# A change to a kernel

A Trainium2 kernel in raw Bass. Each change is traced through the code before it is run; then its result is given, and at the end why.

## The inputs

From the reference program:

~~~python
kernel_name = 'mk_decoder_preln_d1_seqx_r8_8889a7'
~~~

The reference program's inputs, by name, type and shape:

~~~text
x: float32 [8, 256, 256]
ctx_2048: float32 [8, 1601, 256]
L0_attn_Wq: float32 [256, 2048]
L0_attn_Wk: float32 [256, 512]
L0_attn_Wv: float32 [256, 512]
L0_attn_Wo: float32 [2048, 256]
L0_xattn_q_w: float32 [256, 256]
L0_xattn_q_b: float32 [256]
L0_xattn_k_w: float32 [256, 256]
L0_xattn_k_b: float32 [256]
L0_xattn_v_w: float32 [256, 256]
L0_xattn_v_b: float32 [256]
L0_xattn_k_img_w: float32 [256, 256]
L0_xattn_k_img_b: float32 [256]
L0_xattn_v_img_w: float32 [256, 256]
L0_xattn_v_img_b: float32 [256]
L0_xattn_o_w: float32 [256, 256]
L0_xattn_o_b: float32 [256]
L0_xattn_norm_q_w: float32 [256]
L0_xattn_norm_k_w: float32 [256]
L0_xattn_norm_k_img_w: float32 [256]
L0_ffn_Wr: float32 [256, 8]
L0_ffn_Wg: float32 [8, 256, 256]
L0_ffn_Wu: float32 [8, 256, 256]
L0_ffn_Wd: float32 [8, 256, 256]
~~~

## The kernel

This version passes the check below. Parts that the changes do not touch are left out, as marked.

~~~python
import concourse.bass as bass
from concourse import mybir
from contextlib import ExitStack
F32 = mybir.dt.float32
BF16 = mybir.dt.bfloat16
I32 = mybir.dt.int32
ALU = mybir.AluOpType
ACT = mybir.ActivationFunctionType
X_AXIS = mybir.AxisListType.X
P = 128
B, S, D = 8, 256, 256
NT = B * S // P
FT = D // P
LN_EPS, RMS_EPS = 1e-5, 1e-6
HQ, HKV, HD, WIN = 16, 4, 128, 64
NBLK = S // WIN
NSTEP = NBLK * 2
P_RING = 4
NH, XD = 16, 16
N_TXT, N_IMG = 1344, 257
NKEY = N_TXT + N_IMG
KT_TILES = -(-NKEY // P)
LAST = NKEY - (KT_TILES - 1) * P
MIX = N_TXT // P
HALF = N_TXT - MIX * P
NG = 4
XSTEP = NG * KT_TILES
PARTS = [(0, 0), (0, 1), (1, 0), (1, 1), (0, 2), (2, 0), (1, 2)]
KROWS = 16 * len(PARTS)
MAXN = N_TXT // 3
MAX_CHUNKS = [(0, MAXN), (MAXN, MAXN), (2 * MAXN, MAXN), (N_TXT, N_IMG)]
UNITS = 4 * 2 * len(MAX_CHUNKS)
XP_RING = 4
CHUNKS = [(0, 2), (2, 4), (4, 6), (6, 8), (8, 10), (10, 11), (11, 13)]
NCH = len(CHUNKS)
MAX_WINDOWS = [(0, 11), (11, 23), (23, 35), (37, 49)]
K_STEPS = (20, 21, 22, 24, 25, 27, 29)
RMS_OPS = 12
VW = XD + 1
E, F = 8, 256
TG = 4
def kinds_of(t):
    return [(0, 0, P)] if t < MIX else [(0, 0, HALF), (1, HALF, P)] if t == MIX else [(1, 0, key_count(t))]
def chunk_of(t):
    return next((j, t - t0) for j, (t0, t1) in enumerate(CHUNKS) if t0 <= t < t1)
def v_slots(t):
    return (t,) if t < MIX else (MIX, MIX + 1) if t == MIX else (t + 1,)
def key_count(t):
    return LAST if t == KT_TILES - 1 else P
CONTEXT_EVENTS = [e for j, (t0, t1) in enumerate(CHUNKS) for e in [("ct", j)] + [("kv", t) for t in range(t0, t1)]]
EARLY = 9
def early_events():
    return [("xT", 2), ("q", 2)] + [(k, 2, i) for k, i in CONTEXT_EVENTS[:EARLY]]
def squares(e):
    return [("sq", e[1], t) for t in ((KT_TILES, KT_TILES + 1) if e[0] == "q" else (e[2],))]
def with_squares(events):
    return [x for e in events for x in [e] + (squares(e) if e[0] in ("q", "kv") else [])]
def attention_events(tail, prep, early):
    mid = {s: [] for s in range(XSTEP)}
    end = {s: [] for s in range(XSTEP)}
    late = {s: [] for s in range(XSTEP)}
    used = set()
    def use(s, e):
        mid[s] += [e]
        used.add(s)
    def context_event(s, e):
        end[s] += [e]
        if e[0] in ("q", "kv"):
            (mid[s + 1] if s + 1 < XSTEP else end[s]).extend(squares(e))
    def free_step(s):
        while s in used:
            s += 1
        used.add(s)
        return s
    if tail:
        use(2, ("otr", -1, 3))
        use(4, ("atr", -1))
        use(6, ("oproj", -1))
    for hg in range(NG - 1):
        use(KT_TILES * (hg + 1) + 2, ("otr", 0, hg))
    for hg, (s0, s1) in enumerate(MAX_WINDOWS[:NG - 1 + prep]):
        for u in range(UNITS):
            s, part = divmod(u * (s1 - s0) * 3 // UNITS, 3)
            (mid, end, late)[part][s0 + s] += [("mx", hg + 1, u)]
        late[s1 - 1] += [("mred", hg + 1)]
        end[s1] += [("mpost", hg + 1)]
        used.add(s1)
    if prep:
        at = 0
        for k, i in CONTEXT_EVENTS[EARLY:]:
            at = free_step(at)
            context_event(at, (k, 1, i))
        for k in range(RMS_OPS):
            end[at + 1 + k // 6] += [("rms", k)]
        at += 1 + RMS_OPS // 6
        end[at - 1] += [("sc", 0), ("sc", 1)]
        use(at + 1, ("qt",))
        mid[at + 2] += [("k2", 0)]
        end[at + 3] += [("qp", 0)]
        assert at + 1 < K_STEPS[0]
        for j, at in enumerate(K_STEPS):
            end[at - 2] += [("sc", j + 1)] if j else []
            assert at not in used
            use(at, ("kt", j))
            mid[at + 1] += [("k2", j + 1)]
        end[at + 1] += [("kq", 0)]
        end[at + 3] += [("ctx",)]
        end[MAX_WINDOWS[2][1]] += [("kq", 1)]
        end[3 * KT_TILES + 1] += [("kq", 2)]
    if early:
        at = MAX_WINDOWS[2][1] + 1
        end[at - 2] += [("ln", 2)]
        for e in early_events():
            at = free_step(max(at, 3 * KT_TILES + 3) if e[0] == "ct" else at)
            context_event(at, e)
    ev = []
    for s in range(XSTEP):
        hg, t = divmod(s, KT_TILES)
        ev.append(("st", s))
        ev += mid[s]
        if s:
            ev.append(("pv", 0, s - 1))
        elif tail:
            ev.append(("pv", -1, XSTEP - 1))
        if s == 0:
            ev += [("vc", 0, KT_TILES - 2), ("vc", 0, KT_TILES - 1)]
        if t == 0 and (hg or tail):
            ev.append(("oev", 0, hg - 1) if hg else ("oev", -1, NG - 1))
        if prep and s - 3 * KT_TILES - 2 >= 0:
            ev.append(("vc", 1, s - 3 * KT_TILES - 2))
        ev += end[s] + late[s]
    if prep:
        ev.append(("kq", 3))
    return ev
def first_events():
    ev = [("ctx0",), ("ln", 1)] + with_squares([("xT", 1), ("q", 1)] + [(k, 1, i) for k, i in CONTEXT_EVENTS])
    ev += [("vc", 1, t) for t in range(KT_TILES - 2)]
    ev += [("rms", k) for k in range(RMS_OPS)] + [("sc", j) for j in range(NCH + 1)] + [("qt",)]
    for j in range(NCH):
        ev += [("kt", j), ("k2", j)]
    ev += [("k2", NCH), ("qp", 0), ("kq", 0), ("ctx",)] + [("kq", g) for g in range(1, NG)] + [("ln", 2)]
    early = with_squares(early_events())
    for u in range(UNITS):
        ev.append(("mx", NG, u))
        if u % 2 and early:
            ev.append(early.pop(0))
    return ev + early + [("mred", NG), ("mpost", NG)]
def last_events():
    return [("pv", -1, XSTEP - 1), ("oev", -1, NG - 1), ("otr", -1, NG - 1), ("atr", -1), ("oproj", -1)]
MISC = ("xT", "q", "ct", "kv", "qt", "kt", "mpost", "otr", "atr", "oproj")
TURNS = {
    "first": first_events(),
    "head": attention_events(tail=False, prep=True, early=True),
    "body": attention_events(tail=True, prep=True, early=True),
    "near": attention_events(tail=True, prep=True, early=False),
    "foot": attention_events(tail=True, prep=False, early=False),
    "last": last_events(),
}
MISC_COUNT = {k: sum(e[0] in MISC for e in v) for k, v in TURNS.items()}
def numbered(turn, b):
    base = 0
    for name, count in (("first", 1), ("head", 1), ("body", B - 3), ("near", 1), ("foot", 1), ("last", 1)):
        if name == turn:
            break
        base += MISC_COUNT[name] * count
    if turn == "body":
        base += (b - 1) * MISC_COUNT["body"]
    n = 0
    out, place = [], {}
    for e in TURNS[turn]:
        out.append((e, base + n))
        if e[0] in MISC:
            place[e] = base + n
            n += 1
    return out, place
def decoder_layer(nc, a, out):
    ctx = ExitStack()
    with ctx:
        def sb(name, shape, dt=F32, stack=ctx):
            return stack.enter_context(nc.sbuf_tensor(name, shape, dt))
        def sem(name):
            return ctx.enter_context(nc.semaphore(name))
        X = sb("X", [P, NT, D])
        ident = sb("ident", [P, P])
        identb = sb("identb", [P, P], BF16)
        stats = sb("stats", [P, NT, 6])
        meanvar = sb("meanvar", [P, NT, 2])
        rstd = sb("rstd", [P, NT])
        newton_v = sb("newton_v", [P, NT])
        newton_t = sb("newton_t", [P, NT])
        newton_i = sb("newton_i", [P, NT], I32)
        newton_y = sb("newton_y", [P, NT], I32)
        pair = [ctx.enter_context(nc.psum_tensor(f"pair{i}", [P, 2, 512], F32)) for i in range(2)]
        bank = [ctx.enter_context(nc.psum_tensor(f"bank{i}", [P, 512], F32)) for i in range(4)]
        with ExitStack() as sa:
            XT = sb("XT", [P, FT, B * S], stack=sa)
            XN = sb("XN", [P, NT, D], stack=sa)
            wq = sb("wq", [P, FT, HQ * HD], stack=sa)
            wk = sb("wk", [P, FT, HKV * HD], stack=sa)
            wv = sb("wv", [P, FT, HKV * HD], stack=sa)
            wo = sb("wo", [P, HQ, D], stack=sa)
            QT = sb("QT", [P, NBLK, HQ, WIN], stack=sa)
            KT = sb("KT", [P, HKV, S], stack=sa)
            VT = sb("VT", [P, HKV, S], stack=sa)
            V = sb("V", [P, 3, HKV * HD], stack=sa)
            PA = sb("PA", [P, P_RING, 512], stack=sa)
            PT = sb("PT", [P, 2, 512], stack=sa)
            OT = sb("OT", [P, HQ, S], stack=sa)
            maskf = sb("maskf", [P, 3, P], stack=sa)
            mask = sb("mask", [P, 3, 4, P], BF16, stack=sa)
            rowmax = sb("rowmax", [P, P_RING, 4], stack=sa)
            negmax = sb("negmax", [P, P_RING, 4], stack=sa)
            rowsum = sb("rowsum", [P, P_RING, 4], stack=sa)
            rowinv = sb("rowinv", [P, P_RING, 4], stack=sa)
        with ExitStack() as sbk:
            xq_w = sb("xq_w", [P, FT, D], stack=sbk)
            xkv_w = [sb(f"xkv_w{i}", [P, FT, 2 * D], stack=sbk) for i in range(2)]
            xo_w = sb("xo_w", [P, FT, D], stack=sbk)
            xq_b = sb("xq_b", [P, D], stack=sbk)
            xkv_b = [sb(f"xkv_b{i}", [P, 2 * D], stack=sbk) for i in range(2)]
            xo_b = sb("xo_b", [P, D], stack=sbk)
            norm_w = sb("norm_w", [P, 3, FT], stack=sbk)
            kv = sb("kv", [P, KT_TILES, 2 * D], stack=sbk)
            ctxk = kv[:, :, 0:D]
            Vn = kv[:, :, D:2 * D]
            xn = sb("xn", [P, FT, D], stack=sbk)
            xT = sb("xT", [P, FT, S], stack=sbk)
            qraw = xn
            ctxT = sb("ctxT", [P, 2, FT, 2 * P], stack=sbk)
            Vc = sb("Vc", [P, KT_TILES + 1, NH, VW], stack=sbk)
            kw = sb("kw", [P, 2, FT, 2 * P], stack=sbk)
            kp = sb("kp", [P, 3, FT, NKEY], BF16, stack=sbk)
            qw = sb("qw", [P, FT, S], stack=sbk)
            qp = sb("qp", [P, 3, FT, S], BF16, stack=sbk)
            KS = sb("KS", [P, NG, 4, NKEY], BF16, stack=sbk)
            QS = sb("QS", [P, NG, 4, S], BF16, stack=sbk)
            PX = sb("PX", [P, XP_RING, 2, 512], stack=sbk)
            kindf = PX[0:2, :, :, :].rearrange("p a b n -> p (a b n)")[:, 0:NKEY]
            kind = kp[0:2, 0, 0, :]
            Osb = sb("Osb", [P, 2, S], stack=sbk)
            attn = sb("attn", [P, 2, D], stack=sbk)
            attnT = sb("attnT", [P, FT, S], stack=sbk)
            junk = sb("junk", [P, D], stack=sbk)
            oproj = sb("oproj", [P, 2, D], stack=sbk)
            sumsq = sb("sumsq", [P, KT_TILES + 2], stack=sbk)
            kq_rstd = sb("kq_rstd", [P, KT_TILES + 2], stack=sbk)
            xmax = sb("xmax", [P, 2, 4, 4], stack=sbk)
            m8 = sb("m8", [P, 2, 2, 4], stack=sbk)
            mneg = sb("mneg", [P, 2, 8], stack=sbk)
            mT = sb("mT", [8, S], BF16, stack=sbk)
            oinv = sb("oinv", [P, 2, 2, 4], stack=sbk)
            otmp = sb("otmp", [P, 2, 2, 64], stack=sbk)
        with ExitStack() as sc:
            XT3 = sb("XT3", [P, FT, B * S], stack=sc)
            XN3 = sb("XN3", [P, NT, D], stack=sc)
            wr = sb("wr", [P, FT, E], stack=sc)
            tri = sb("tri", [P, E, E], stack=sc)
            wg = sb("wg", [P, 2, FT, F], stack=sc)
            wu = sb("wu", [P, 2, FT, F], stack=sc)
            wd = sb("wd", [P, 2, FT, D], stack=sc)
            logit = sb("logit", [P, NT, E], stack=sc)
            prob = sb("prob", [P, NT, E], stack=sc)
            beats = sb("beats", [P, NT, E, E], stack=sc)
            ties = sb("ties", [P, NT, E, E], stack=sc)
            rank = sb("rank", [P, NT, E], stack=sc)
            gate = sb("gate", [P, NT, E], stack=sc)
            top = sb("top", [P, NT], stack=sc)
            topsum = sb("topsum", [P, NT], stack=sc)
            silu = sb("silu", [P, 2, 512], stack=sc)
            hT = sb("hT", [P, 2, FT, 512], stack=sc)
        chain = sem("chain")
        load_x = [sem(f"load_x{i}") for i in range(4)]
        load_const = sem("load_const")
        load_qkv = sem("load_qkv")
        load_o = sem("load_o")
        const_ready = sem("const_ready")
        xn_ready = sem("xn_ready")
        xt_made = sem("xt_made")
        xt_ready = sem("xt_ready")
        a_kv = sem("a_kv")
        a_kv_evac = sem("a_kv_evac")
        a_q = sem("a_q")
        a_q_evac = sem("a_q_evac")
        a_score = sem("a_score")
        a_negmax = sem("a_negmax")
        a_exp = sem("a_exp")
        a_norm = sem("a_norm")
        a_turned = sem("a_turned")
        a_pt = sem("a_pt")
        a_pv = sem("a_pv")
        a_o_evac = sem("a_o_evac")
        load_b = sem("load_b")
        zero_rows = sem("zero_rows")
        kind_ready = sem("kind_ready")
        kind_rows = sem("kind_rows")
        b_init = sem("b_init")
        ctx_loaded = sem("ctx_loaded")
        gone_ahead = sem("gone_ahead")
        misc_full = sem("misc_full")
        misc_free = sem("misc_free")
        b_xn = sem("b_xn")
        v_copied = sem("v_copied")
        sq_done = sem("sq_done")
        rms_step = sem("rms_step")
        scaled = sem("scaled")
        r1_done = sem("r1_done")
        k2_done = sem("k2_done")
        split_done = sem("split_done")
        kq_loaded = [sem(f"kq_loaded{g}") for g in range(NG)]
        smax_made = sem("smax_made")
        smax_done = sem("smax_done")
        mneg_ready = sem("mneg_ready")
        mT_ready = sem("mT_ready")
        m_rows = sem("m_rows")
        st_made = sem("st_made")
        exp_done = sem("exp_done")
        pv_done = sem("pv_done")
        o_evac = sem("o_evac")
        attn_part = sem("attn_part")
        x_added = sem("x_added")
        load_r = sem("load_r")
        load_w = [sem(f"load_w{i}") for i in range(2)]
        c_logit = sem("c_logit")
        c_shift = sem("c_shift")
        c_exp = sem("c_exp")
        c_gate = sem("c_gate")
        c_gu = sem("c_gu")
        c_silu = sem("c_silu")
# ... lines 329 to 332 left out
        A_KV_EVAC = 9
        A_KV = 7
        CTX_DMAS = 4
        KQ = 16 * 2 * len(PARTS)
# ... lines 337 to 339 left out
        def dve_link(eng):
            count = [0]
            def link(ins):
                count[0] += 1
                ins.then_inc(chain, 1)
                eng.wait_ge(chain, count[0])
            return link
# ... lines 347 to 360 left out
        def norm_stats(eng, loads=False):
            link = dve_link(eng)
            for t in range(NT):
                if loads and t % 4 == 0:
                    eng.wait_ge(load_x[t // 4], 16)
                ins = eng.bn_stats(stats[:, t, :], X[:, t, :])
# ... lines 367 to 373 left out
        def norm_rows(eng, dst):
            for t in range(NT):
                ins = eng.tensor_scalar(dst[:, t, :], X[:, t, :], meanvar[:, t, 0:1], rstd[:, t:t + 1],
                                        ALU.subtract, ALU.mult)
                if t % 2:
                    ins.then_inc(xn_ready, 1)
        @block.sync
        def _(sp):
# ... lines 382 to 390 left out
            def wt(name):
                return a[name].rearrange("(f p) n -> p f n", p=P)
# ... lines 393 to 407 left out
            def load_ctx(c):
                cc = c_[bass.ds(c, 1)].rearrange("o k d -> (o k) d")
                sp.dma_start(ctxk[:, 0:MIX, :],
                             cc[N_IMG:N_IMG + MIX * P, :].rearrange("(t p) d -> p t d", p=P)).then_inc(ctx_loaded, 16)
                sp.dma_start(ctxk[0:HALF, MIX, :], cc[N_IMG + MIX * P:NKEY, :]).then_inc(ctx_loaded, 16)
                sp.dma_start(ctxk[HALF:P, MIX, :], cc[0:P - HALF, :]).then_inc(ctx_loaded, 16)
                sp.dma_start(ctxk[:, MIX + 1, :], cc[P - HALF:2 * P - HALF, :]).then_inc(ctx_loaded, 16)
                sp.dma_start(ctxk[0:LAST, MIX + 2, :], cc[2 * P - HALF:N_IMG, :]).then_inc(ctx_loaded, 16)
            def turn(name, b):
                c = b + 1
                events, place = numbered(name, b)
                for e, n in events:
# ... lines 420 to 426 left out
                    elif e[0] in ("qp", "kq"):
# ... lines 428 to 436 left out
                        for i, (pk, pq) in enumerate(PARTS):
                            if e[0] == "kq":
                                sp.dma_start(KS[16 * i:16 * i + 16, g, :, :],
                                             kp[64 * r:64 * r + 64, pk, half, :]).then_inc(kq_loaded[g], 16)
                            if g or e[0] == "qp":
                                sp.dma_start(QS[16 * i:16 * i + 16, g, :, :],
                                             qp[64 * r:64 * r + 64, pq, half, :]).then_inc(kq_loaded[g], 16)
# ... lines 444 to 462 left out
            def load_expert(e, i):
                for w, n in ((wg, "L0_ffn_Wg"), (wu, "L0_ffn_Wu"), (wd, "L0_ffn_Wd")):
                    sp.dma_start(w[:, i, :, :],
                                 a[n][bass.ds(e, 1)].rearrange("o (f p) n -> p (o f) n", p=P)).then_inc(load_w[i], 16)
# ... lines 467 to 479 left out
        def _(pe):
            def turn_all(src, count0):
                for i in range(NT // 2):
                    pe.wait_ge(xn_ready, count0 + i + 1)
                    if count0 + i >= 2:
                        pe.wait_ge(xt_ready, count0 + i - 1)
                    for f in range(FT):
                        for u in range(2):
                            mm = pe.transpose(bank[i % 2][:, f * 256 + u * P:f * 256 + (u + 1) * P],
                                              src[:, 2 * i + u, f * P:(f + 1) * P], ident[:, :])
                    mm.then_inc(xt_made, 1)
# ... lines 491 to 496 left out
                def project(dst, w, head, ft_src):
                    for f in range(FT):
                        mm = pe.matmul(dst, w[:, f, head * HD:(head + 1) * HD], XT[:, f, bass.ds(ft_src, S)],
                                       start=(f == 0), stop=(f == FT - 1))
                    return mm
                def kv_heads(k):
                    w = wk if k < 2 else wv
                    pe.wait_ge(a_kv_evac, 1 + A_KV_EVAC * b + k)
                    for u in range(2):
                        mm = project(bank[3][:, u * S:(u + 1) * S], w, 2 * (k % 2) + u, b * S)
                    mm.then_inc(a_kv, 1)
                def q_heads(k):
                    pe.wait_ge(a_q_evac, 1 + 8 * b + k)
                    for u in range(2):
                        mm = project(bank[2][:, u * S:(u + 1) * S], wq, 2 * k + u, b * S)
                    mm.then_inc(a_q, 1)
                def v_turn(t):
                    pe.wait_ge(a_kv_evac, 1 + A_KV_EVAC * b + 4 + 2 * t)
                    for g in range(HKV):
                        mm = pe.transpose(bank[3][:, g * P:(g + 1) * P], VT[:, g, t * P:(t + 1) * P], ident[:, :])
                    mm.then_inc(a_kv, 1)
# ... lines 518 to 547 left out
                def turn_probs(i):
                    pe.wait_ge(a_norm, NSTEP * b + i + 1)
                    pe.wait_ge(a_pt, NSTEP * b + i + 1)
                    for q in range(4):
                        mm = pe.transpose(pair[1][:, i % 2, q * P:(q + 1) * P], PA[:, i % P_RING, q * P:(q + 1) * P],
                                          ident[:, :])
                    mm.then_inc(a_turned, 1)
                def values(i):
                    blk, j = divmod(i, 2)
                    if i == 0:
                        pe.wait_ge(a_kv_evac, 1 + A_KV_EVAC * b + 8)
                    pe.wait_ge(a_pt, 2 + NSTEP * b + i + 1)
                    pe.wait_ge(a_o_evac, NSTEP * b + i + 1)
                    for gg in range(2):
                        g = 2 * j + gg
                        mm = pe.matmul(bank[i % 2][:, gg * 256:(gg + 1) * 256], V[:, (0, 0, 2, 1)[blk], g * HD:(g + 1) * HD],
                                       PT[:, i % 2, gg * 256:(gg + 1) * 256], start=True, stop=True)
                    mm.then_inc(a_pv, 1)
# ... lines 566 to 580 left out
            ST, SM, OB, MB = pair, (bank[0], bank[1]), bank[2], bank[3]
# ... lines 582 to 585 left out
            def turn(name, b):
                c = b + 1
                events, place = numbered(name, b)
                for e, n in events:
                    kind_, arg = e[0], e[1:]
                    if kind_ in MISC and not (name == "first" and n == 0):
                        pe.wait_ge(misc_free, n)
                    if kind_ == "st":
# ... lines 594 to 720 left out
            def gate_up(i, e, g):
                n = TG * e + g
                for m in range(FT):
                    pe.wait_ge(c_h, 2 * n + m + 1)
                    for j, w in enumerate((wg, wu)):
                        for f in range(FT):
                            mm = pe.matmul(pair[m][:, j, :], w[:, i, f, m * P:(m + 1) * P],
                                           XT3[:, f, 512 * g:512 * (g + 1)], start=(f == 0), stop=(f == FT - 1))
                    mm.then_inc(c_gu, 1)
            def down(i, e, g):
                n = TG * e + g
                pe.wait_ge(c_h, 2 + 2 * n + 2)
                for u in range(2):
                    pe.wait_ge(c_down_evac, 2 * n + u + 1)
                    for t in range(2):
                        for m in range(FT):
                            o = (2 * u + t) * P
                            mm = pe.matmul(bank[u][:, t * D:(t + 1) * D], hT[:, g % 2, m, o:o + P], wd[:, i, m, :],
                                           start=(m == 0), stop=(m == FT - 1))
                    mm.then_inc(c_down, 1)
# ... lines 741 to 750 left out
        def _(act):
# ... lines 752 to 754 left out
            def move_all(dst, count0):
                for i in range(NT // 2):
                    act.wait_ge(xt_made, count0 + i + 1)
                    act.activation(dst[:, :, 256 * i:256 * (i + 1)], bank[i % 2][:, :].rearrange("p (f n) -> p f n", f=FT),
                                   ACT.Copy).then_inc(xt_ready, 1)
# ... lines 760 to 780 left out
            ST, OB, MB = pair, bank[2], bank[3]
# ... lines 782 to 788 left out
            def turn(name, b):
# ... lines 790 to 792 left out
                for e, n in events:
                    kind_, arg = e[0], e[1:]
                    if kind_ == "st":
# ... lines 796 to 799 left out
                        act.activation(PX[0:kn, s % XP_RING, :, :], ST[s % 2][0:kn, :, :], ACT.Exp,
                                       scale=float(XD) ** -0.5).then_inc(exp_done, 1)
                    elif kind_ == "oev":
                        bb, g = b + arg[0], arg[1]
                        act.wait_ge(pv_done, XP_RING + XSTEP * bb + KT_TILES * (g + 1))
# ... lines 805 to 854 left out
                    elif kind_ == "vc":
                        cb, t = b + arg[0], arg[1]
                        if not (name in ("first", "head") and cb in (0,)):
                            act.wait_ge(pv_done, XP_RING + XSTEP * (cb - 1) + (NG - 1) * KT_TILES + t + 1)
                        for v, (i, r0, r1) in zip(v_slots(t), kinds_of(t)):
# ... lines 860 to 878 left out
        def _(dve):
# ... lines 880 to 923 left out
            SM, OB, MB = (bank[0], bank[1]), bank[2], bank[3]
# ... lines 925 to 936 left out
            def turn(name, b):
# ... lines 938 to 940 left out
                for e, n in events:
# ... lines 942 to 995 left out
                    elif kind_ == "kv":
                        t = arg[1]
                        dve.wait_ge(misc_full, n + 1)
                        if not (name == "first" and arg[0] == 1):
                            dve.wait_ge(v_copied, (KT_TILES + 1) * (b + arg[0] - 1) + v_slots(t)[-1] + 1)
                        for i, r0, r1 in kinds_of(t):
                            ins = dve.tensor_tensor(kv[r0:r1, t, :], MB[r0:r1, :], xkv_b[i][r0:r1, :], ALU.add)
                        ins.then_inc(misc_free, 1)
                    elif kind_ == "rms":
                        if arg[0] == 0:
                            dve.wait_ge(sq_done, (KT_TILES + 2) * (c + 1))
                        else:
                            dve.wait_ge(rms_step, RMS_OPS * c + arg[0])
                        inverse_root(dve, arg[0], sumsq[:, :], 1.0 / D, RMS_EPS, KT_TILES + 2, kq_rstd[:, :])\
                            .then_inc(rms_step, 1)
                    elif kind_ == "sc":
                        j = arg[0]
                        dve.wait_ge(rms_step, RMS_OPS * (c + 1))
# ... lines 1014 to 1058 left out
            def hidden(e, g):
                n = TG * e + g
                for m in range(FT):
                    dve.wait_ge(c_silu, 2 * n + m + 1)
                    if g >= 2:
                        dve.wait_ge(c_down, 2 * (n - 1))
                    dve.tensor_tensor(hT[:, g % 2, m, :], silu[:, m, :], pair[m][:, 1, :], ALU.mult).then_inc(c_h, 1)
            def add(e, g):
                n = TG * e + g
                for u in range(2):
                    dve.wait_ge(c_down, 2 * n + u + 1)
                    for t in range(2):
                        tile = 4 * g + 2 * u + t
                        ins = dve.scalar_tensor_tensor(out=X[:, tile, :], in0=bank[u][:, t * D:(t + 1) * D],
                                                       scalar=gate[:, tile, bass.ds(e, 1)], in1=X[:, tile, :],
                                                       op0=ALU.mult, op1=ALU.add)
                    ins.then_inc(c_down_evac, 1)
# ... lines 1076 to 1121 left out
def kernel(**inputs):
# ... lines 1123 to 1125 left out
    def constants():
        r = _np.arange(P)[:, None] % WIN
        k = _np.arange(P)[None, :]
        own = (k < WIN) & (k <= r)
        std = (k >= r + 1) & (k <= r + WIN)
        swap = ((k < WIN) & (k <= r)) | ((k >= WIN) & (k - WIN >= r + 1))
        mask = _np.stack([_np.where(m, 0.0, -1e30) for m in (own, std, swap)], 1).astype(_np.float32)
        tri = _np.broadcast_to(_np.tril(_np.ones((E, E), _np.float32), -1), (P, E, E))
        kinds = _np.zeros((2, NKEY), _np.float32)
        kinds[0, :N_TXT] = 1.0
        kinds[1, N_TXT:] = 1.0
        return {"c_ident": _np.eye(P, dtype=_np.float32), "c_mask": mask, "c_tri": _np.ascontiguousarray(tri), "c_kind": kinds}
# ... lines 1138 to 1146 left out
    for name, v in data.items():
        v = _np.ascontiguousarray(v)
        arrays[f"in_{name}"] = v
        aps[name] = nc.dram_tensor(f"in_{name}", v.shape, mybir.dt.from_np(v.dtype), kind="ExternalInput").ap()
    out = nc.dram_tensor("out_x", (B, S, D), F32, kind="ExternalOutput").ap()
# ... lines 1152 to 1155 left out
~~~

## The check

Each version is built for the chip and then run in the instruction-level simulator with its race detector on. The run must end, and the outputs must be finite and agree with the reference within bounds. A version can fail by a data race, a semaphore race, a deadlock, NaN or inf, wrong values, a read of memory that it has not written, or a refusal by the build. The simulator fills memory that was never written with NaN and refuses most reads of bytes that still belong to an earlier tile. The race detector takes semaphore waits and drains, with what follows from them, as order. Queue order serves between TensorE's matmuls and transposes, except in the row-tile case below; on another engine it does not order a compute instruction's write after an earlier compute instruction's read, whatever the distance. It also counts as data races, when nothing orders them, two engines on one PSUM bank and 32-partition quadrant, reads included; two matmuls from different row tiles of one tiling mode into one bank and quadrant; and two Pool instructions in which different Q7 cores both read or both write the same 16 partitions, the cores being counted from each operand's start partition. A wait on an engine's compute instruction covers its earlier compute instructions. Most reads of SBUF or PSUM bytes last written under another tensor's name are refused, padding included.

## Change 1, to the kernel above

~~~diff
--- before.py
+++ after.py
@@ -34,7 +34,7 @@
 CHUNKS = [(0, 2), (2, 4), (4, 6), (6, 8), (8, 10), (10, 11), (11, 13)]
 NCH = len(CHUNKS)
 MAX_WINDOWS = [(0, 11), (11, 23), (23, 35), (37, 49)]
-K_STEPS = (20, 21, 22, 24, 25, 27, 29)
+K_STEPS = (20, 22, 24, 25, 27, 29, 30)
 RMS_OPS = 12
 VW = XD + 1
 E, F = 8, 256
@@ -91,7 +91,7 @@
             at = free_step(at)
             context_event(at, (k, 1, i))
         for k in range(RMS_OPS):
-            end[at + 1 + k // 6] += [("rms", k)]
+            (mid, end, late)[k % 6 // 2][at + 1 + k // 6] += [("rms", k)]
         at += 1 + RMS_OPS // 6
         end[at - 1] += [("sc", 0), ("sc", 1)]
         use(at + 1, ("qt",))
@@ -99,7 +99,7 @@
         end[at + 3] += [("qp", 0)]
         assert at + 1 < K_STEPS[0]
         for j, at in enumerate(K_STEPS):
-            end[at - 2] += [("sc", j + 1)] if j else []
+            end[at - 3] += [("sc", j + 1)] if j else []
             assert at not in used
             use(at, ("kt", j))
             mid[at + 1] += [("k2", j + 1)]
@@ -122,10 +122,10 @@
             ev.append(("pv", 0, s - 1))
         elif tail:
             ev.append(("pv", -1, XSTEP - 1))
+        if t == 0 and (hg or tail):
+            ev.append(("oev", 0, hg - 1) if hg else ("oev", -1, NG - 1))
         if s == 0:
             ev += [("vc", 0, KT_TILES - 2), ("vc", 0, KT_TILES - 1)]
-        if t == 0 and (hg or tail):
-            ev.append(("oev", 0, hg - 1) if hg else ("oev", -1, NG - 1))
         if prep and s - 3 * KT_TILES - 2 >= 0:
             ev.append(("vc", 1, s - 3 * KT_TILES - 2))
         ev += end[s] + late[s]
~~~

### Trace

1. The diff, hunk by hunk.
- `K_STEPS` becomes (20, 22, 24, 25, 27, 29, 30). This moves the `kt`, `k2`, `sc`, `kq` 0 and `ctx` events, and so touches `kw`, `kp`, `misc_full` and `kq_loaded`.
- The `rms` events spread over `mid`, `end` and `late` by `k % 6 // 2`. This touches `sumsq`, `kq_rstd` and `rms_step`.
- `sc` j+1 goes to `end[at - 3]` instead of `end[at - 2]`. This touches `ctxk` and `scaled`.
- `oev` is emitted before the two `vc` events at s = 0. This touches `Osb`, `Vc`, `pv_done` and `v_copied`.

2. Constants: NKEY = 1601, KT_TILES = 13, XSTEP = 52, RMS_OPS = 12, NCH = 7. `CONTEXT_EVENTS` has 20 entries, so 11 remain after EARLY = 9.

3. K_STEPS: do the asserts hold? Used steps in a body turn are 2, 4, 6, 15, 28, 41 and 11, 23, 35, 49. The 11 context events take 0, 1, 3, 5, 7, 8, 9, 10, 12, 13, 14, leaving at = 14. After `at += 1 + RMS_OPS // 6`, at = 17 and `qt` sits at 18, which is < 20. In the head turn (no tail) the events take 0 to 10, so at = 10, then 13, with `qt` at 14. None of 20, 22, 24, 25, 27, 29, 30 is used before its `use`. Both asserts pass, and `numbered` recounts MISC from the same lists.

4. Does `sc` run too early? With at - 3, sc 2 to sc 7 land at the end of steps 19, 21, 22, 24, 26, 27. If sc j+1 reuses a slot of sc j-1, its reader is kt j-2: kt 0 at 20 precedes sc 3 at 21, kt 1 at 22 is in `mid` before sc 4 at the end of 22, kt 2 at 24 precedes sc 5, kt 3 at 25 precedes sc 6, kt 4 at 27 is in `mid` before sc 7. The event order leaves no cycle here; the rest of the `sc` branch is left out.

5. `rms` spread, head turn, at = 10 on entry. k = 0..5 go to step 11 and k = 6..11 to step 12. At step 12, k % 6 // 2 gives: rms 6, 7 in `mid[12]`, rms 8, 9 in `end[12]`, rms 10, 11 in `late[12]`. Then at becomes 13 and `end[at - 1] += [("sc", 0), ("sc", 1)]` appends to `end[12]`.

So is the whole chain still ahead of sc 0? The emitter writes `ev += end[s] + late[s]`, giving for step 12: ..., rms 8, rms 9, sc 0, sc 1, ..., rms 10, rms 11. Sc 0 now precedes the last two links. Before the change all six were in `end[12]` ahead of sc 0.

6. What does sc 0 wait for? The DVE branch prints `dve.wait_ge(rms_step, RMS_OPS * (c + 1))`. The rms branch, in the same DVE `turn` loop, issues `inverse_root(...).then_inc(rms_step, 1)`, one per event, and waits `RMS_OPS * c + arg[0]`. If c is 1 in the head, the first turn having supplied 12, sc 0 needs 24. Rms 0 to 9 bring the semaphore to 22. Rms 10 and 11 stand later on the same DVE stream, which is stopped at the wait. Whatever c is, two of the twelve increments are missing. No printed line on another engine increments `rms_step`, and the name's increments match one per rms event. The DVE never passes.

7. Does the body repeat it? There at = 14: rms 10, 11 are in `late[16]`, and sc 0 is in `end[16]`. The same cycle stands there, but the head meets it first. The `first` turn builds its own list, with all `rms` ahead of `sc`, and is untouched.

8. Rms 0 in `mid[11]` or `mid[15]`: the square of the last key tile was appended to that same `mid` list earlier, by `context_event`, so `sq_done` can arrive; rms 0 follows it in the list.

9. `oev` ahead of `vc` at s = 0: with tail, `oev` (-1, 3) waits pv_done 4 + 52(b-1) + 52, and `vc` 0, 12 waits 4 + 52(b-1) + 39 + 13, the same number. The pv event precedes both in the list. This swap is harmless on the printed lines.

10. Weighing: the self-wait of step 6 is certain on every schedule, as one in-order stream waits for its own later instructions. With DVE stopped, the other engines run out of work and stall. No earlier race appears in the changed places. The forecast is a deadlock in the head turn, at sc 0 of step 12.

Verdict before the run: it deadlocks (chance of passing: 2 in 100).

### Result

The version deadlocked.

~~~text
DeadlockException: Deadlock detected!
simulate(): machine quiescent with 41 timeline(s) still parked — deadlock:
  core 0 I-10353: parked on SemWait { wait: SyncWait { sync_type: semaphore, id: 132, ant_name: Some("misc_free"), wait_mode: sem_ge_imm, wait_value: Some(55), wait_reg: None }, receive_overhead_ns: 35 }
  core 0 I-1485: parked on SemWait { wait: SyncWait { sync_type: semaphore, id: 146, ant_name: Some("smax_done"), wait_mode: sem_ge_imm, wait_value: Some(72), wait_reg: None }, receive_overhead_ns: 29 }
[cut]
~~~

## Trying a fix

Step 6 found it: `sc` 0 needs `rms_step` 24, but `rms` 10 and 11 stand behind it. The PE's `smax_done` 72 is likely a max unit behind that block; `misc_free` 55 is release of the head's `qt`, number 54. The message is cut.

~~~diff
--- before.py
+++ after.py
@@ -94,5 +94,5 @@
             (mid, end, late)[k % 6 // 2][at + 1 + k // 6] += [("rms", k)]
         at += 1 + RMS_OPS // 6
-        end[at - 1] += [("sc", 0), ("sc", 1)]
+        late[at - 1] += [("sc", 0), ("sc", 1)]
         use(at + 1, ("qt",))
         mid[at + 2] += [("k2", 0)]
~~~

In `late[at - 1]` both `sc` events follow `rms` 10 and 11, in head step 12 and body step 16, so all twelve increments precede the wait. `qt` and `kt` 0 still come later, and no count changes. The spread of `rms` stays. The remaining risk is a fault hidden so far in the moved `K_STEPS` or in `sc` at `at - 3`, the rest of whose branch is left out; the printed slot order holds. Chance of passing: 86 in 100.

The patched version passed the check.

The run confirms that `late[at - 1]` lets the simulated kernel finish with correct outputs; the patched version was not run on a chip. It cures the fault: both `sc` events now follow the whole chain, in head, body and near turns alike. The `rms` spread stays, and only the place of `sc` 0 and 1 inside their step is given up. The try's reading of `smax_done` 72 rests on left-out lines, and the message does not name the engine. The part of the message that is shown does not name `rms_step` either; the cause rests on the printed wait and increments and on the pass of this patch, which moves only the two `sc` events. No other hunk was tested alone.

## Why change 1 failed

The rule comes from the code: a stream cannot pass a wait that only its own later instructions can meet. Before the change all of `rms` 6 to 11 stood in the same `end` list as `sc` 0, appended ahead of it, so the wait always found the full count. A chip would hang too; the Trainium skill's page on hangs names unsatisfiable semaphore waits as a cause.

The trace in hindsight. The trace's forecast was right. Step 6 decided it, on the order found in step 5, and its numbers recount.

Step 6 took c = 1 for the head from an unprinted DVE line, while noting that the shortfall of two holds for any c. Step 7's body case repeats the order, but the failing run stopped before it could show it. The pass of the patched version, which moves only the two `sc` events, settles the doubts on `K_STEPS`, `at - 3` and the `oev` swap taken together, as far as this check goes.

To carry over. When a chain of events is spread over sublists that are emitted in a fixed order, check that every consumer waiting for the whole chain on the same engine is in a sublist, and a position, after the chain's last link.
